# A change to a kernel

A Trainium2 kernel in Tile. Each change is traced through the code before it is run; then its result is given, and at the end why.

## The inputs

The reference program's inputs, by name, type and shape:

~~~text
x: float32 [4096, 256]
adj: float32 [4096, 4096]
L0_gnn_W: float32 [256, 256]
L0_gnn_b: float32 [256]
L0_gnn_a: float32 [8, 64]
L1_gnn_weight: float32 [256, 256]
L1_gnn_bias: float32 [256]
L2_gnn_W1: float32 [64, 256]
L2_gnn_W2: float32 [64, 64]
L2_gnn_W3: float32 [64, 256]
L2_gnn_U1: float32 [2, 256, 256]
L2_gnn_U2: float32 [2, 256, 256]
L2_gnn_ln_g: float32 [256]
L2_gnn_ln_b: float32 [256]
L3_gnn_W: float32 [512, 256]
L3_gnn_b: float32 [256]
~~~

## The kernel

This version passes the check below. Parts that the changes do not touch are left out, as marked.

~~~python
import math
from contextlib import ExitStack
import concourse.bass as bass
import concourse.tile as tile
from concourse import mybir
from concourse._compat import with_exitstack
from concourse.masks import make_identity
F32 = mybir.dt.float32
I32 = mybir.dt.int32
F32R = mybir.dt.float32r
BF16 = mybir.dt.bfloat16
FP8 = mybir.dt.float8e4
# ... lines 13 to 17 left out
PSUM = bass.MemoryType.PSUM
DRAM = bass.MemoryType.DRAM
P = 128
# ... lines 21 to 27 left out
ABOVE = (10.0, 14.0)
# ... lines 29 to 33 left out
    return bass.AP(tensor=v.tensor, offset=v.offset, ap=[[0, P], [1, n]])
class Net:
# ... lines 36 to 38 left out
        self.N, self.D = self.x.shape
        self.NB = self.N // P
        assert self.D == 256 and self.N % 1024 == 0 and self.N <= 4096
        self.rows = lambda a: a.rearrange("(b p) d -> p b d", p=P)
    def constants(self):
        nc = self.nc
        pool = self.ctx.enter_context(self.tc.tile_pool(name="const", bufs=1))
        self.ident = pool.tile([P, P], F32, name="ident")
# ... lines 47 to 52 left out
    def moments(self, pool, src):
        nc = self.nc
        n = src.shape[1]
        stats = pool.tile([P, n, nc.vector.BN_STATS_DIM], F32, name="ln_stats")
        mv = pool.tile([P, n, nc.vector.BN_AGGR_DIM], F32, name="ln_mv")
        rstd = pool.tile([P, n], F32, name="ln_rstd")
        for q in range(n):
            nc.vector.bn_stats(stats[:, q, :], src[:, q, :])
            nc.vector.bn_aggr(mv[:, q, :], stats[:, q, :])
        var = pool.tile([P, n], F32, name="ln_var")
        nc.gpsimd.tensor_scalar_add(var, mv[:, :, 1], EPS)
        nc.gpsimd.tensor_tensor(rstd, var, self.power.to_broadcast([P, n]), ALU.pow)
        return mv, rstd
    def layernorm(self, pool, dst, src, engine=None):
        mv, rstd = self.moments(pool, src)
        for q in range(src.shape[1]):
            (engine or self.nc.vector).tensor_scalar(dst[:, q, :], src[:, q, :], mv[:, q, 0:1], rstd[:, q:q + 1],
                                                     op0=ALU.subtract, op1=ALU.mult)
    def transposed(self, psum, pool, src, name, bufs=2, out=None):
        nc = self.nc
        n = src.shape[1]
        if out is None:
            out = pool.tile([P, 2, n * P], F32, name=name, bufs=bufs)
        for c in range(2):
            ps = psum.tile([P, 512], F32, name="ps_tp")
            for q in range(n):
                nc.tensor.transpose(ps[:, q * P:(q + 1) * P], src[:, q, c * P:(c + 1) * P], self.ident)
            nc.scalar.copy(out[:, c, :], ps[:, :n * P])
        return out
# ... lines 82 to 90 left out
    def split(self, dst, src):
        self.nc.scalar.copy(dst[:, 0, :], src)
        self.nc.vector.tensor_sub(dst[:, 1, :], src, dst[:, 0, :].bitcast(F32))
    def open_x(self):
        pool = self.ctx.enter_context(self.tc.tile_pool(name="x", bufs=1, side="right"))
        self.X = pool.tile([P, self.NB, self.D], F32, name="X")
    def open_split(self):
        pool = self.ctx.enter_context(self.tc.tile_pool(name="split", bufs=1))
        self.XD = pool.tile([P, self.NB, 2, self.D], F32R, name="XD")
    def out_space(self):
        pool = self.ctx.enter_context(self.tc.tile_pool(name="xos", bufs=1, space=DRAM))
        self.xo = pool.tile([self.NB, P, 2, self.D], F32, name="xo")
    def adj_space(self):
        N, NB = self.N, self.NB
        pool = self.ctx.enter_context(self.tc.tile_pool(name="adjs", bufs=1, space=DRAM))
# ... lines 106 to 122 stand in the diff
            na = pool.tile([P, G, self.IT], U8, name="na", bufs=2 * (self.NB // G))
            self.nc.scalar.dma_start(na, self.nad[b * P // self.IT, :, g * G:(g + 1) * G, :])
            nas.append(na)
        return nas
    def adj_pieces(self, pool, nas, b, G=8):
        nc = self.nc
        at = b * P % self.IT
        if at == 0:
            nas[:] = self.bytes_of(pool, b)
        pieces = []
        for g in range(self.NB // G):
            a = pool.tile([P, G, P], F32R, name="adj_piece", bufs=2 * (self.NB // G))
            edges = nas[g][:, :, at:at + P].bitcast(FP8)
            if g % 2:
                nc.scalar.mul(a, edges, 2.0 ** 5)
# ... lines 138 to 141 left out
    def layer0(self):
        nc, tc, NB, D, N = self.nc, self.tc, self.NB, self.D, self.N
        H, C = 8, 32
        C1 = C + 1
        IT = min(1024, N)
        Q = IT // P
        keep = self.ctx.enter_context(tc.tile_pool(name="l0k", bufs=1, space=DRAM))
        self.fits = keep.tile([1, 1], I32, name="fits")
        with ExitStack() as ctx:
            pool = ctx.enter_context(tc.tile_pool(name="l0", bufs=1))
            dram = ctx.enter_context(tc.tile_pool(name="l0d", bufs=1, space=DRAM))
# ... lines 153 to 156 left out
            lpd = dram.tile([H, N], F32, name="lpd")
            def row_logits(t, h, it):
                nc.gpsimd.dma_start(t, bass.AP(tensor=lpd.tensor, offset=lpd.offset + h * N + it * IT, ap=[[0, P], [1, IT]]))
# ... lines 160 to 168 left out
            X, xr = self.X, self.rows(self.x)
            gp = ctx.enter_context(tc.tile_pool(name="l0gm", bufs=1))
            work = ctx.enter_context(tc.tile_pool(name="l0w", bufs=2))
            psum = ctx.enter_context(tc.tile_pool(name="l0ps", bufs=2, space=PSUM))
# ... lines 173 to 248 left out
        with self.tc.If(self.nc.values_load(self.fits, min_val=0, max_val=1) == 0):
            self.general0()
    def factors0(self, wp, ps, both, nlc, fac):
        nc, NB = self.nc, self.NB
# ... lines 253 to 258 left out
        pt = ps.tile([P, 512], F32, name="ps_tp")
# ... lines 260 to 266 left out
        pb = ps.tile([P, 512], F32, name="ps_tp")
# ... lines 268 to 288 left out
    def sums0(self, both, nlc, fac, lpd, nad, zd, gmd, then):
        nc, tc, NB, D, N = self.nc, self.tc, self.NB, self.D, self.N
        H, C = 8, 32
        C1 = C + 1
        W = H * C1
        IT = min(1024, N)
        with ExitStack() as ctx:
            wp = ctx.enter_context(tc.tile_pool(name="l0a", bufs=1))
            work = ctx.enter_context(tc.tile_pool(name="l0aw", bufs=2))
            pre = ctx.enter_context(ExitStack())
            ps = pre.enter_context(tc.tile_pool(name="l0aps", bufs=1, space=PSUM))
# ... lines 300 to 315 left out
            src = wp.tile([P, NB, 2, 2, W], F32R, name="src")
# ... lines 317 to 320 left out
            pt = ps.tile([P, 512], F32, name="ps_sum")
            xr = self.rows(self.x)
            bb = b0.to_broadcast([P, 2, D + 2 * H])
            for b in range(0, NB, 2):
                two = slice(b, b + 2)
# ... lines 326 to 328 left out
                for c in range(2):
                    for q in range(2):
                        at = (2 * c + q) * P
                        nc.tensor.transpose(px[:, at:at + P], x[:, q, c * P:(c + 1) * P], self.ident)
                xT = work.tile([P, 2, 2 * P], F32, name="xT")
# ... lines 334 to 345 left out
                pl = ps.tile([P, 512], F32, name="ps_tp")
# ... lines 347 to 374 left out
            psz = ctx.enter_context(tc.tile_pool(name="l0apz", bufs=4, space=PSUM))
            nc.vector.tensor_copy(self.diagr, self.diag)
            def factored(b):
                v = work.tile([P, H, 2, C1], F32, name="vf")
                part = lambda i, k: src[:, b, i, k].rearrange("p (h c) -> p h c", h=H).bitcast(F32)
# ... lines 380 to 391 left out
            G = 4
            for b in range(0, NB, 2):
                it, i = divmod(b * P, IT)
                pz = [psz.tile([P, 2, 512], F32, name="pz") for _ in range(2)]
# ... lines 396 to 426 left out
    def general0(self):
        nc, tc, NB, D, X = self.nc, self.tc, self.NB, self.D, self.X
        H, C = 8, 32
        C1 = C + 1
        IT = 512
        Q = IT // P
        G = min(8, NB)
        with ExitStack() as ctx:
# ... lines 435 to 443 left out
            with ExitStack() as pre:
                wp = pre.enter_context(tc.tile_pool(name="l0pre", bufs=1))
                ps = pre.enter_context(tc.tile_pool(name="l0ps", bufs=2, space=PSUM))
# ... lines 447 to 455 left out
                for g in range(NB // 4):
                    xT = self.transposed(ps, wp, X[:, 4 * g:4 * g + 4, :], "xT")
# ... lines 458 to 473 left out
            ep = ctx.enter_context(tc.tile_pool(name="l0e", bufs=2))
            ps_bc = ctx.enter_context(tc.tile_pool(name="l0bc", bufs=2, space=PSUM))
            ps_o = ctx.enter_context(tc.tile_pool(name="l0o", bufs=2, space=PSUM))
            ps_t = ctx.enter_context(tc.tile_pool(name="l0t", bufs=1, space=PSUM))
            ps_z = ctx.enter_context(tc.tile_pool(name="l0z", bufs=1, space=PSUM))
            with tc.For_i(0, NB, Q) as i0:
# ... lines 480 to 489 left out
                for q in range(Q):
                    pz = ps_z.tile([P, 512], F32, name="pz")
# ... lines 492 to 499 left out
                def largest(h):
# ... lines 501 to 508 left out
                    pt = ps_t.tile([P, 512], F32, name="pt")
# ... lines 510 to 530 left out
                def attend(h, bc, e0):
                    po = ps_o.tile([C1, IT], F32, name="po")
                    for g in range(NB // 2):
                        e1 = ep.tile([P, 2, IT], F32, name="e1", bufs=3)
                        e2 = ep.tile([P, 2, IT], F32, name="e2", bufs=2)
# ... lines 536 to 550 left out
                    pt = ps_t.tile([P, 512], F32, name="pt")
# ... lines 552 to 561 left out
                ahead = largest(0)
                for h in range(H):
                    now, ahead = ahead, (largest(h + 1) if h + 1 < H else None)
                    attend(h, *now)
                xs = X[:, bass.ds(i0, Q), :]
# ... lines 567 to 573 left out
    def layer1(self):
        nc, tc, NB, D, X = self.nc, self.tc, self.NB, self.D, self.X
        with self.ctx1 as ctx:
            pool, w1, bias, dg = self.pool1, self.weight1, self.bias1, self.diagr
            work = ctx.enter_context(tc.tile_pool(name="l1w", bufs=2))
            psum = ctx.enter_context(tc.tile_pool(name="l1ps", bufs=2, space=PSUM))
            XD = self.XD
            for g in range(NB // 4):
                xT = self.transposed(psum, work, X[:, 4 * g:4 * g + 4, :], "xT")
                for q in range(4):
                    ps = psum.tile([P, 512], F32, name="ps_sup")
                    for c in range(2):
                        nc.tensor.matmul(ps[:, :D], xT[:, c, q * P:(q + 1) * P], w1[:, c, :],
                                         start=(c == 0), stop=(c == 1))
                    self.split(XD[:, 4 * g + q], ps[:, :D])
            pd = psum.tile([P, 512], F32, name="ps_sup")
            for jc in range(NB):
                nc.tensor.matmul(pd, dg[:, jc:jc + 1].to_broadcast([P, P]), XD[:, jc].rearrange("p s d -> p (s d)"),
                                 start=(jc == 0), stop=(jc == NB - 1))
            row = pool.tile([P, D], F32, name="row1")
            nc.vector.tensor_add(row, pd[:, :D], bias)
            nc.vector.tensor_add(row, row, pd[:, D:])
            nas = []
            ahead = self.adj_pieces(work, nas, 0)
            for b in range(NB):
# ... lines 599 to 605 stand in the diff
                                         start=(jc == 0), stop=(jc == NB - 1))
                if b + 1 < NB:
                    ahead = self.adj_pieces(work, nas, b + 1)
                xb = X[:, b:b + 1, :]
                nc.vector.tensor_add(xb[:, 0], xb[:, 0], ps[:, :D])
                nc.vector.tensor_add(xb[:, 0], xb[:, 0], ps[:, D:])
                nc.vector.tensor_add(xb[:, 0], xb[:, 0], row)
                self.layernorm(work, xb, xb)
    def layer2(self):
        nc, tc, NB, D, X, N = self.nc, self.tc, self.NB, self.D, self.X, self.N
        A = 64
        HALF = N // 2
        with ExitStack() as ctx:
            pool = ctx.enter_context(tc.tile_pool(name="l2", bufs=1))
            work = ctx.enter_context(tc.tile_pool(name="l2w", bufs=2))
            psum = ctx.enter_context(tc.tile_pool(name="l2ps", bufs=2, space=PSUM))
# ... lines 622 to 629 stand in the diff
            aw2 = pre[:A, 256:256 + A]
            w1 = pre[:A, 320:576].rearrange("p (c m) -> p c m", c=2)
            for t, w in ((aw1, self.aw1t), (aw3, self.aw3t)):
                nc.scalar.dma_start(t, w.rearrange("(c p) m -> p c m", p=P))
            nc.scalar.dma_start(aw2, self.aw2t)
            for c in range(2):
                pt = psum.tile([P, 512], F32, name="ps_tp")
                nc.tensor.transpose(pt[:A, :P], aw1[:, c, :], self.ident)
                nc.scalar.copy(w1[:, c, :], pt[:A, :P])
# ... lines 639 to 648 stand in the diff
            nc.vector.reciprocal(rdeg, rdeg)
# ... lines 650 to 660 stand in the diff
                nc.vector.memset(cs[:, i:i + 1], v)
            spread = pool.tile([P, NB], F32, name="spread")
            hvar = pool.tile([P, NB], F32, name="hvar")
            qsp = pool.tile([P, NB], F32, name="qsp")
            lnr = pool.tile([P, NB], F32, name="lnr")
            Zs = pool.tile([P, NB], F32, name="Zs")
            above = pool.tile([P, NB], F32, name="above")
            cuts = pool.tile([P, NB], F32, name="cuts")
            hids = pool.tile([P, NB], F32, name="hids")
            ties = pool.tile([P, NB], F32, name="ties")
            M = N // 256
# ... lines 672 to 682 stand in the diff
                nc.scalar.dma_start(xd[b, :, 0, :], X[:, b, :])
            def at(b):
                return bass.ds(b, 1)
            def keys(src):
                ws, qg, qs = es
                kr = ws[:, 0:NB * (A + 1)].rearrange("p (b m) -> p b m", m=A + 1)
                kept = work.tile([P, 2048], F32, name="v", bufs=1)
                mom = kept[:, :2 * A + 1]
                mom1 = kept[:A, 136:265]
                id2 = kept[:A, 272:400].rearrange("p (s m) -> p s m", s=2)
                sums = kept[A:A + 1, 400:528].rearrange("p (s m) -> p s m", s=2)
                for s in range(2):
                    nc.vector.tensor_copy(id2[:, s, :], self.ident[:A, :A])
                nc.vector.tensor_copy(mom1[:, :A], self.ident[:A, :A])
                nc.vector.memset(kr[:, :, A:A + 1], 1.0)
# ... lines 698 to 720 stand in the diff
                nc.vector.tensor_scalar_mul(mom1[:, A:], pm[:A, :A + 1], 1.0 / N)
                nc.vector.tensor_copy(sums[:, 0], pm[A:A + 1, :A])
                nc.vector.tensor_scalar_mul(sums[:, 1], sums[:, 0], -1.0 / N / N)
# ... lines 724 to 732 stand in the diff
                pc = psum.tile([P, 512], F32, name="ps_tp")
                nc.tensor.matmul(pc[:, :A], id2.rearrange("p s m -> p (s m)"), mom1[:, A:2 * A], start=True, stop=True)
                nc.vector.tensor_copy(mom[:, A:2 * A], pc[:, :A])
                return mom, qs, qg
            def spreads(mom, qs, qg):
                for g in range(NB // 4):
# ... lines 739 to 747 stand in the diff
                    nc.scalar.copy(t, pg[:, :, :A])
                    nc.vector.tensor_mul(t, t, pg[:, :, A:])
                    nc.vector.tensor_reduce(hvar[:, 4 * g:4 * g + 4], t, AX.X, ALU.add)
                nc.vector.tensor_scalar_max(hvar, hvar, 1e-6)
# ... lines 752 to 754 left out
                nc.vector.tensor_scalar(hvar, hvar, 0.5, -0.7, op0=ALU.mult, op1=ALU.add)
                nc.vector.tensor_scalar_add(qsp, spread, QUANTILE[-1])
            def product(q, out, **exp):
                e2 = out.rearrange("p (c n) -> p c n", n=1024)
# ... lines 759 to 766 stand in the diff
                    else:
                        nc.scalar.copy(to, pl.rearrange("p s n -> p (s n)"))
            def small(name, n=1, bufs=2):
                return work.tile([P, n], F32, name=name, bufs=bufs)
            def fma(out, x, scale, bias, func=AF.Identity):
                nc.scalar.activation(out, x, func, scale=scale, bias=bias)
                return out
            def evaluate(name, e, c, bufs=2):
                S = small(name, bufs=bufs)
                junk = work.tile([P, N], BF16, name="v", bufs=1)
# ... lines 777 to 784 stand in the diff
                Z = Zs[:, b:b + 1]
                nc.vector.tensor_reduce(Z, zp, AX.X, ALU.add)
                return e
            def guessed(e, b, above):
                Z = Zs[:, b:b + 1]
                t = small("t")
                nc.scalar.activation(t, Z, AF.Ln, scale=(1 - TOP_P) / N)
                fma(t, t, -1.0, hvar[:, b:b + 1], AF.Relu)
                fma(t, t, -1.0, cs[:, 8:9], AF.Relu)
                z = small("z")
                fma(z, t, QUANTILE[0], cs[:, 2:3])
                for k in (3, 4):
                    fma(z, z, t, cs[:, k:k + 1])
                fma(z, z, t, qsp[:, b:b + 1])
                c1 = small("c1", bufs=3)
                nc.scalar.activation(c1, z, AF.Exp, scale=spread[:, b:b + 1])
                nc1 = small("nc1")
                nc.scalar.mul(nc1, c1, -1.0)
                ri = small("ri", bufs=3)
                nc.scalar.activation(z, z, AF.Square)
                fma(ri, z, 0.5, lnr[:, b:b + 1], AF.Exp)
                w = small("w", bufs=3)
                nc.scalar.mul(w, Z, ri)
                nc.scalar.mul(w, w, -TOP_P)
                far = small("far", bufs=3)
                few = small("few")
                fma(few, ri, above, cs[:, 6:7], AF.Relu)
                fma(few, few, 1e9, cs[:, 9:10])
                fma(far, ri, above, cs[:, 10:11], AF.Square)
                fma(far, far, 1.0, few)
                if b < 2:
                    S1 = evaluate("S1", e, c1, bufs=3)
                else:
                    S1 = small("S1", bufs=3)
                    fs = small("fs", 4)
# ... lines 820 to 835 left out
            def nucleus(e, b, c1, c2, S1, g1, ri, w, far, evals):
# ... lines 837 to 839 left out
                def refined(k, S0, g0, c, ri):
# ... lines 841 to 847 left out
                    def now(S):
                        d, to = small(f"d{k}"), small(f"ri{k}")
# ... lines 850 to 903 left out
                nc.vector.tensor_tensor_scan(bef[:, 1:], ones.to_broadcast([P, TOPS]), top, bef[:, 0:1],
                                             op0=ALU.mult, op1=ALU.add)
                tmp = small("tmp", TOPS, 1)
                cut, K = cuts[:, b:b + 1], ties[:, b:b + 1]
                nc.vector.scalar_tensor_tensor(tmp, bef[:, :TOPS], thr, top, op0=ALU.is_ge, op1=ALU.mult)
                nc.vector.tensor_reduce(cut, tmp, AX.X, ALU.max)
                kept = small("kept", TOPS, 1)
                nc.vector.tensor_scalar(kept, bef[:, :TOPS], thr, None, op0=ALU.is_lt)
                nc.vector.scalar_tensor_tensor(tmp, top, cut, kept, op0=ALU.is_equal, op1=ALU.mult, accum_out=K)
                r = small("r")
                nc.vector.tensor_mul(tmp, kept, bef[:, 1:])
                nc.vector.tensor_reduce(r, tmp, AX.X, ALU.max)
                nc.vector.scalar_tensor_tensor(r, Z, 1e-12, r, op0=ALU.mult, op1=ALU.max)
                nc.vector.reciprocal(r, r)
                nxt = small("nxt")
                nc.vector.tensor_scalar(tmp, top, cut, 1e30, op0=ALU.is_le, op1=ALU.mult)
                nc.vector.tensor_tensor(tmp, tmp, top, ALU.max)
                nc.vector.tensor_reduce(nxt, tmp, AX.X, ALU.min)
                nc.vector.tensor_tensor(nxt, nxt, hi, ALU.min)
                nc.vector.tensor_scalar(rest, cand, cut, None, op0=ALU.is_equal)
                with nc.allow_low_precision(reason="counts up to 16"):
                    nc.vector.tensor_reduce(tin[:, b, :], rest.rearrange("p (j k) -> p j k", k=16), AX.X, ALU.add)
                nc.vector.tensor_tensor_scan(tto[:, b, :], ones.to_broadcast([P, T]), tin[:, b, :], 0.0,
                                             op0=ALU.mult, op1=ALU.add)
                edge = small("edge", T)
# ... lines 929 to 934 left out
            def mend(step, e, r):
                row = settled()
                with tc.If(nc.values_load(row[:, NB:], min_val=0, max_val=1) == 0):
                    with tc.For_i(0, NB - 1, 1) as b:
# ... lines 939 to 951 stand in the diff
            def settled():
                ok = work.tile([P, NB], F32, name="okay", bufs=1)
                tmp = work.tile([P, NB], F32, name="okt", bufs=1)
                nc.vector.tensor_scalar(tmp, Zs, 1e30, None, op0=ALU.is_lt)
# ... lines 956 to 967 left out
                nc.vector.tensor_reduce(tmp, tto, AX.X, ALU.max)
                nc.vector.scalar_tensor_tensor(ok, tmp, 0.0, ok, op0=ALU.is_equal, op1=ALU.mult)
                pt = psum.tile([P, 512], F32, name="ps_tp")
                nc.tensor.transpose(pt[:NB, :P], ok, self.ident)
                each = work.tile([NB, 1], F32, name="each", bufs=1)
                nc.vector.tensor_reduce(each, pt[:NB, :P], AX.X, ALU.min)
                pt = psum.tile([P, 512], F32, name="ps_tp")
                nc.tensor.transpose(pt[:1, :NB], each, self.ident[:NB, :NB])
                row = work.tile([1, NB + 1], I32, name="row", bufs=1)
                nc.vector.tensor_copy(row[:, :NB], pt[:1, :NB])
                nc.vector.tensor_reduce(row[:, NB:], pt[:1, :NB], AX.X, ALU.min)
# ... lines 979 to 986 stand in the diff
                nb = work.tile([P, 1], F32, name="nb")
                nc.vector.tensor_reduce(nb, e, AX.X, ALU.max)
                nc.vector.tensor_scalar(nb, nb, -1.0, LOG_LIFT, op0=ALU.mult, op1=ALU.add)
                Z = work.tile([P, 1], F32, name="Z")
                nc.scalar.activation(e, e, AF.Exp, bias=nb, accum_out=Z)
                return e, Z
            def exact_nucleus(e, Z):
                CH = 1024
                thr = work.tile([P, 1], F32, name="thr")
                nc.vector.tensor_scalar_mul(thr, Z, TOP_P)
                junk = work.tile([P, N], BF16, name="v", bufs=1)
# ... lines 998 to 1018 left out
                sums = work.tile([P, N // CH], F32, name="sums")
                before = -1.0
                for c in range(N // CH):
                    ec = e[:, c * CH:(c + 1) * CH]
                    two = work.tile([P, 2, CH], F32, name="v", bufs=1)
                    eq, cnt = two[:, 0, :], two[:, 1, :]
                    nc.vector.tensor_scalar(eq, ec, tf, None, op0=ALU.is_equal)
                    nc.vector.tensor_tensor_scan(cnt, ones.to_broadcast([P, CH]), eq, before, op0=ALU.mult, op1=ALU.add)
                    last = work.tile([P, 1], F32, name="last")
                    nc.vector.tensor_copy(last, cnt[:, CH - 1:CH])
                    before = last
                    nc.vector.scalar_tensor_tensor(eq, cnt, lim[:, 0:1], eq, op0=ALU.is_ge, op1=ALU.mult)
                    nc.vector.scalar_tensor_tensor(ec, ec, tf, ec, op0=ALU.is_ge, op1=ALU.mult)
                    nc.vector.scalar_tensor_tensor(ec, eq, lim[:, 1:2], ec, op0=ALU.mult, op1=ALU.add,
                                                   accum_out=sums[:, c:c + 1])
                r = work.tile([P, 1], F32, name="r")
                nc.vector.tensor_reduce(r, sums, AX.X, ALU.add)
# ... lines 1036 to 1042 stand in the diff
                    for k in range(4):
                        jc = 4 * g + k
# ... lines 1045 to 1107 stand in the diff
                    part = work.tile([P, 2, D], F32R, name="part", bufs=1)
                    self.split(part, pz[:, D:])
                    nc.scalar.dma_start(xfd[at(b)].rearrange("o p s d -> (o p) s d"), part.bitcast(F32))
                nc.scalar.copy(h[:, 0], pz[:, :D])
                nc.scalar.dma_start(xo[at(b), :, 1].rearrange("o p d -> (o p) d"), h[:, 0])
            for step in range(2):
# ... lines 1114 to 1150 stand in the diff
                            ahead3(b - 1, h)
                        mend(step, e, r)
                        n = NB - step
# ... lines 1154 to 1172 stand in the diff
        with ExitStack() as ctx:
            pool = ctx.enter_context(tc.tile_pool(name="l3", bufs=1))
            work = ctx.enter_context(tc.tile_pool(name="l3w", bufs=2))
            psum = ctx.enter_context(tc.tile_pool(name="l3ps", bufs=4, space=PSUM))
            bias = self.load_row(pool, self.b3, "bias3")
            rdeg = pool.tile([P, NB], F32, name="rdeg3")
            nc.vector.tensor_scalar_max(rdeg, self.deg, 1.0)
            nc.vector.reciprocal(rdeg, rdeg)
            out = self.rows(self.out)
            nas = []
            def product(ps, a, jc):
                nc.tensor.matmul(ps, a[jc // G][:, jc % G, :], self.XD[:, jc].rearrange("p s d -> p (s d)"),
                                 start=(jc == 0), stop=(jc == NB - 1))
            def products(b):
                ps = psum.tile([P, 512], F32, name="ps_adj")
                a = pieces.pop(b)
                for jc in range(NB - 1):
                    product(ps, a, jc)
                return b, ps, a
            def close(b, ps, a, done=False):
                if not done:
                    product(ps, a, NB - 1)
                x = work.tile([P, 2, D], F32, name="x", bufs=3)
                nc.scalar.dma_start(x, self.xo[b])
                low = work.tile([P, D], F32, name="low")
                nc.scalar.mul(low, ps[:, D:], rdeg[:, b:b + 1])
                nc.vector.tensor_add(x[:, 1], x[:, 1], bias)
                h = work.tile([P, 1, D], F32, name="h")
                nc.vector.tensor_add(x[:, 1], x[:, 1], low)
                nc.vector.scalar_tensor_tensor(h[:, 0], ps[:, :D], rdeg[:, b:b + 1], x[:, 1], op0=ALU.mult, op1=ALU.add)
                nc.vector.scalar_tensor_tensor(h[:, 0], h[:, 0], 0.0, x[:, 0], op0=ALU.max, op1=ALU.add)
                y = work.tile([P, 1, D], F32, name="y")
                self.layernorm(work, y, h)
                nc.scalar.dma_start(out[:, b, :], y[:, 0])
# ... lines 1207 to 1265 left out
~~~

## The check

Each version is built for the chip and then run in the instruction-level simulator with its race detector on. The run must end, and the outputs must be finite and agree with the reference within bounds. A version can fail by a data race, a semaphore race, a deadlock, NaN or inf, wrong values, a read of memory that it has not written, or a refusal by the build. The simulator fills memory that was never written with NaN and refuses most reads of bytes that still belong to an earlier tile. Tile gives a tile its slot at its first write; tiles of one tag take their slots in the order in which the code first writes them, while other ready work may be reordered; a deadlock over slots is found when the kernel is built. The race detector takes semaphore waits and drains, with what follows from them, as order. Queue order serves between TensorE's matmuls and transposes, except in the row-tile case below; on another engine it does not order a compute instruction's write after an earlier compute instruction's read, whatever the distance. It also counts as data races, when nothing orders them, two engines on one PSUM bank and 32-partition quadrant, reads included; two matmuls from different row tiles of one tiling mode into one bank and quadrant; and two Pool instructions in which different Q7 cores both read or both write the same 16 partitions, the cores being counted from each operand's start partition. A wait on an engine's compute instruction covers its earlier compute instructions. Most reads of SBUF or PSUM bytes last written under another tensor's name are refused, padding included.

## Change 1, to the kernel above

~~~diff
--- before.py
+++ after.py
@@ -106,17 +106,29 @@
         self.IT = min(1024, N)
         self.nad = pool.tile([N // self.IT, P, NB, self.IT], U8, name="nad")
         self.adjs = pool.tile([self.NB, P, self.NB, P], F32, name="adjs")
-    def adj_product(self, pool, ps, b, rhs, bufs=5, G=8, own=None):
+    def keep(self, pool, a, b, g, G=8):
         nc = self.nc
-        if own is not None:
-            nc.tensor.matmul(ps, *own, start=True, stop=False)
+        to = self.adjs[b, :, g * G:(g + 1) * G, :]
+        k = b - g * G
+        if not 0 <= k < G:
+            nc.sync.dma_start(to, a.bitcast(F32))
+            return
+        own = pool.tile([P, P], F32R, name="adj_own")
+        nc.gpsimd.tensor_add(own, a[:, k, :].bitcast(F32), self.ident)
+        nc.sync.dma_start(to[:, k, :], own.bitcast(F32))
+        for part in (slice(0, k), slice(k + 1, G)):
+            if part.start < part.stop:
+                nc.sync.dma_start(to[:, part, :], a[:, part, :].bitcast(F32))
+    def adj_product(self, pool, ps, b, rhs, bufs=3, G=4):
+        nc = self.nc
         for g in range(self.NB // G):
             a = pool.tile([P, G, P], F32R, name="adj_piece", bufs=bufs)
             nc.sync.dma_start(a.bitcast(F32), self.adjs[bass.ds(b, 1), :, g * G:(g + 1) * G, :].rearrange("o p g i -> (o p) g i"))
             for k in range(G):
                 jc = g * G + k
                 nc.tensor.matmul(ps, a[:, k, :], rhs(jc).rearrange("p s d -> p (s d)"),
-                                 start=(jc == 0 and own is None), stop=(jc == self.NB - 1))
+                                 start=(jc == 0), stop=(jc == self.NB - 1))
+            yield
     def bytes_of(self, pool, b, G=8):
         nas = []
         for g in range(self.NB // G):
@@ -599,7 +611,7 @@
                 ps = psum.tile([P, 512], F32, name="ps_adj")
                 now, ahead = ahead, None
                 for g, a in enumerate(now):
-                    nc.sync.dma_start(self.adjs[b, :, g * 8:(g + 1) * 8, :], a.bitcast(F32))
+                    self.keep(work, a, b, g)
                     for k in range(8):
                         jc = g * 8 + k
                         nc.tensor.matmul(ps, a[:, k, :], XD[:, jc].rearrange("p s d -> p (s d)"),
@@ -622,8 +634,8 @@
             ps1 = ctx.enter_context(tc.tile_pool(name="l2ps1", bufs=1, space=PSUM))
             dram = ctx.enter_context(tc.tile_pool(name="l2d", bufs=1, space=DRAM))
             xo = self.xo
-            w3 = pool.tile([P, 2, 2, D], F32, name="w3")
-            wkq = w3[:, 0].rearrange("p k m -> p (k m)").rearrange("p (c s t a) -> p c s t a", c=2, s=2, t=2)
+            wt = pool.tile([P, 2, 2, D], F32, name="wt")
+            wkq = pool.tile([P, 2, 2, A], F32, name="wkq")
             es = [pool.tile([P, 4096], F32, name=f"e{i}") for i in range(3)]
             pre = es[0]
             aw1, aw3 = (pre[:, i * 128:(i + 1) * 128].rearrange("p (c m) -> p c m", c=2) for i in range(2))
@@ -639,10 +651,8 @@
             for c in range(2):
                 pt = psum.tile([P, 512], F32, name="ps_tp")
                 nc.tensor.matmul(pt[:, :A], w1[:, c, :], aw2, start=True, stop=True)
-                for s in range(2):
-                    nc.vector.tensor_copy(wkq[:, c, s, 1 - s, :], pt[:, :A])
-                    nc.vector.tensor_copy(wkq[:, c, s, s, :], aw3[:, c, :])
-            u = pool.tile([P, 2, 2, D], F32, name="u12")
+                nc.vector.tensor_copy(wkq[:, c, 1, :], pt[:, :A])
+                nc.vector.tensor_copy(wkq[:, c, 0, :], aw3[:, c, :])
             affine = pool.tile([P, D], F32, name="affine")
             rdeg = pool.tile([P, NB], F32, name="rdeg")
             nc.vector.tensor_scalar_add(rdeg, self.deg, 1.0)
@@ -650,11 +660,9 @@
             start = pool.tile([P, 2], I32, name="start")
             nc.vector.memset(start[:, 0:1], LEAST_BITS)
             nc.vector.memset(start[:, 1:2], LEAST_BITS | 1 << (FREE_BITS - 1))
-            identr = pool.tile([P, P], F32R, name="identr")
-            nc.vector.tensor_copy(identr, self.ident)
             ones = pool.tile([P, 1], F32, name="ones")
             nc.vector.memset(ones, 1.0)
-            kT = pool.tile([P, HALF], F32, name="kT")
+            kT = pool.tile([P, N], F32R, name="kT")
             consts = [math.log(math.sqrt(2 * math.pi) / N), *QUANTILE, -FEW, 0.5 * N, 14.0, 0.75, 0.5, 400.0]
             cs = pool.tile([P, len(consts)], F32, name="cs")
             for i, v in enumerate(consts):
@@ -672,11 +680,11 @@
             T = N // 512
             tin = pool.tile([P, NB, T], BF16, name="tin")
             tto = pool.tile([P, NB, T], BF16, name="tto")
-            qd = dram.tile([P, N], F32, name="qd")
-            xd = dram.tile([NB, P, 3, D], F32, name="xd")
+            qd = dram.tile([P, 2, N], F32, name="qd")
+            xd = dram.tile([NB, P, 2, D], F32, name="xd")
+            pd = dram.tile([NB, P, D], F32, name="pd")
             xad = dram.tile([NB, P, D], F32, name="xad")
             xfd = dram.tile([NB, P, 2, D], F32, name="xfd")
-            ahead = dram.tile([NB, P, D], F32, name="ahead")
             rowd = dram.tile([1, NB + 1], I32, name="rowd")
             XD = self.XD
             for b in range(NB):
@@ -698,23 +706,24 @@
                 for g in range(NB // 4):
                     xT = qg[:, g % 2 * 1024:g % 2 * 1024 + 1024].rearrange("p (c m) -> p c m", c=2)
                     self.transposed(psum, work, src[:, 4 * g:4 * g + 4, :], None, out=xT)
-                    s, where = g % 2, g // 2 * 512
-                    half, other = slice(s * A, (s + 1) * A), slice((1 - s) * A, (2 - s) * A)
+                    cols = slice(g * 512, (g + 1) * 512)
                     pk = psum.tile([P, 512], F32, name="ps_tp")
                     for c in range(2):
-                        nc.tensor.matmul(pk, wkq[:, c, s].rearrange("p t m -> p (t m)"), xT[:, c, :],
+                        nc.tensor.matmul(pk, wkq[:, c].rearrange("p t m -> p (t m)"), xT[:, c, :],
                                          start=(c == 0), stop=(c == 1))
-                    nc.vector.tensor_copy(kT[half, where:where + 512], pk[half, :])
-                    here = qs[other, g * 512:(g + 1) * 512]
-                    nc.scalar.copy(here, pk[other, :])
+                    nc.vector.tensor_copy(qs[:A, cols], pk[:A, :])
+                    nc.scalar.copy(qs[A:, cols], pk[A:, :])
+                    qp = qg[A:, 2048 + g % 2 * 1024:2048 + g % 2 * 1024 + 1024].rearrange("p (s m) -> p s m", s=2)
+                    nc.scalar.copy(qp[:, 0].bitcast(F32R), pk[A:, :])
+                    nc.vector.tensor_sub(qp[:, 1].bitcast(F32R), qs[A:, cols], qp[:, 0])
                     pr = psum.tile([P, 512], F32, name="ps_tp")
                     for q in range(4):
-                        nc.tensor.transpose(pr[:, q * A:(q + 1) * A], kT[half, where + q * P:where + (q + 1) * P],
-                                            self.ident[half, half])
+                        nc.tensor.transpose(pr[:, q * A:(q + 1) * A], qs[:A, g * 512 + q * P:g * 512 + (q + 1) * P],
+                                            self.ident[:A, :A])
                     nc.vector.tensor_copy(kr[:, 4 * g:4 * g + 4, :A],
                                           pr[:, :4 * A].rearrange("p (q m) -> p q m", q=4))
                     for t in range(2):
-                        nc.sync.dma_start(qd[t * A:(t + 1) * A, g * 512:(g + 1) * 512], here)
+                        nc.sync.dma_start(qd[t * A:(t + 1) * A, :, cols], qp)
                 pm = ps1.tile([P, 512], F32, name="ps_a")
                 for b in range(NB):
                     nc.tensor.matmul(pm[:A + 1, :A + 1], kr[:, b, :], kr[:, b, :], start=(b == 0), stop=(b == NB - 1))
@@ -724,9 +733,12 @@
                 pc = psum.tile([P, 512], F32, name="ps_tp")
                 nc.tensor.matmul(pc[:, :2 * A + 1], id2.rearrange("p s m -> p (s m)"), mom1, start=True, stop=True)
                 nc.vector.tensor_copy(mom, pc[:, :2 * A + 1])
-                for c in range(2):
-                    kc = kT[:, c * HALF // 2:(c + 1) * HALF // 2]
-                    nc.vector.tensor_scalar(kc, kc, mom[:, 2 * A:], None, op0=ALU.subtract)
+                for c in range(N // 1024):
+                    cols = slice(c * 1024, (c + 1) * 1024)
+                    kc = qs[:A, cols]
+                    nc.vector.tensor_scalar(kc, kc, mom[:A, 2 * A:], None, op0=ALU.subtract)
+                    nc.scalar.copy(kT[:A, cols], kc)
+                    nc.vector.tensor_sub(kT[A:, cols], kc, kT[:A, cols].bitcast(F32))
                 pc = psum.tile([P, 512], F32, name="ps_tp")
                 nc.tensor.matmul(pc[:A, :A], sums[:, 0], sums[:, 1], start=True, stop=True)
                 nc.vector.tensor_add(mom1[:, A:2 * A], mom1[:, A:2 * A], pc[:A, :A])
@@ -739,9 +751,7 @@
                     pg = psum.tile([P, 512], F32, name="ps_tp")
                     for q in range(4):
                         b = 4 * g + q
-                        s = b * P // 512 % 2
-                        other = slice((1 - s) * A, (2 - s) * A)
-                        nc.tensor.matmul(pg[:, q * P:(q + 1) * P], qs[other, b * P:(b + 1) * P], mom[other, :P],
+                        nc.tensor.matmul(pg[:, q * P:(q + 1) * P], qs[A:, b * P:(b + 1) * P], mom[A:, :P],
                                          start=True, stop=True)
                     pg = pg.rearrange("p (q m) -> p q m", q=4)
                     t = qg[:, g % 4 * 256:g % 4 * 256 + 256].rearrange("p (q m) -> p q m", q=4)
@@ -759,8 +769,9 @@
                 for c in range(HALF // 512):
                     pl = psum.tile([P, 2, 512], F32, name="ps_logit", bufs=2)
                     for s in range(2):
-                        nc.tensor.matmul(pl[:, s, :], q[s * A:(s + 1) * A, :],
-                                         kT[s * A:(s + 1) * A, c * 512:(c + 1) * 512], start=True, stop=True)
+                        for t in range(2):
+                            nc.tensor.matmul(pl[:, s, :], q[:, t, :], kT[:, (2 * c + s) * 512:(2 * c + s + 1) * 512],
+                                             start=(t == 0), stop=(t == 1))
                     to = e2[:, c]
                     if exp:
                         nc.scalar.activation(to, pl.rearrange("p s n -> p (s n)"), AF.Exp, accum_out=exp["sums"][:, c:c + 1])
@@ -777,8 +788,8 @@
                 nc.vector.scalar_tensor_tensor(junk, e, c, e, op0=ALU.is_ge, op1=ALU.mult, accum_out=S)
                 return S
             def scores(b):
-                q = work.tile([P, P], F32, name="q", bufs=2)
-                nc.sync.dma_start(q, qd[:, b * P:(b + 1) * P])
+                q = work.tile([P, 2, P], F32R, name="q", bufs=2)
+                nc.sync.dma_start(q.bitcast(F32), qd[:, :, b * P:(b + 1) * P])
                 e = es[b % 3][:, :N]
                 zp = small("zp", HALF // 512)
                 product(q, e, sums=zp)
@@ -939,13 +950,10 @@
                         with tc.If(nc.values_load(row[:, at(b)], min_val=0, max_val=1) == 0):
                             e2, Z = exact_scores(b)
                             r2 = exact_nucleus(e2, Z)
-                            dif = work.tile([P, 1, D], F32, name="dif")
-                            diffuse(dif[:, 0], b)
-                            att = work.tile([P, 1, D], F32, name="att", bufs=1)
-                            attention(att[:, 0], e2, r2)
-                            h = close(step, b, (dif, att))
                             if step == 1:
-                                ahead3(b, h)
+                                ahead3(b, close(b, attention(e2), r2, whole(diffusion(step, b))))
+                            else:
+                                store(b, attention(e2), r2)
                     with tc.If(nc.values_load(row[:, NB - 1:NB], min_val=0, max_val=1) == 0):
                         e2, Z = exact_scores(NB - 1, e)
                         nc.vector.tensor_copy(r, exact_nucleus(e2, Z))
@@ -979,8 +987,8 @@
                 nc.sync.dma_start(rowd, row)
                 return rowd
             def exact_scores(b, e=None):
-                q = work.tile([P, P], F32, name="q", bufs=2)
-                nc.sync.dma_start(q, qd[:, bass.ds(b * P, P)])
+                q = work.tile([P, 2, P], F32R, name="q", bufs=2)
+                nc.sync.dma_start(q.bitcast(F32), qd[:, :, bass.ds(b * P, P)])
                 if e is None:
                     e = es[(NB - 2) % 3][:, :N]
                 product(q, e)
@@ -1036,7 +1044,7 @@
                 nc.vector.scalar_tensor_tensor(r, Z, 1e-12, r, op0=ALU.mult, op1=ALU.max)
                 nc.vector.reciprocal(r, r)
                 return r
-            def attention(dst, e, r):
+            def attention(e, beside=iter(())):
                 pa = ps1.tile([P, 512], F32, name="ps_a")
                 for g in range(NB // 4):
                     pt = psum.tile([P, 512], F32, name="ps_tp")
@@ -1045,63 +1053,84 @@
                         nc.tensor.transpose(pt[:, k * P:(k + 1) * P], e[:, jc * P:(jc + 1) * P], self.ident)
                     aT = work.tile([P, 512], F32, name="aT", bufs=2)
                     nc.scalar.copy(aT, pt)
+                    next(beside, None)
                     for k in range(4):
                         jc = 4 * g + k
                         nc.tensor.matmul(pa[:, :D], aT[:, k * P:(k + 1) * P], X[:, jc, :],
                                          start=(jc == 0), stop=(jc == NB - 1))
-                nc.scalar.mul(dst, pa[:, :D], r)
-            def diffuse(dst, b):
+                return pa[:, :D]
+            def diffusion(step, b):
                 pr = ps1.tile([P, 512], F32, name="ps_r")
-                source = XD[:, at(b)].rearrange("p o s d -> p (o s d)")
-                self.adj_product(work, pr, b, lambda jc: XD[:, jc], bufs=5, G=4, own=(identr, source))
-                nc.scalar.mul(dst, pr[:, D:], rdeg[:, at(b)])
-                nc.vector.scalar_tensor_tensor(dst, pr[:, :D], rdeg[:, at(b)], dst, op0=ALU.mult, op1=ALU.add)
-            EARLY = min(6, NB)
-            def diffusion(step, b):
-                dif = work.tile([P, 1, D], F32, name="dif")
-                diffuse(dif[:, 0], b)
+                yield from self.adj_product(work, pr, b, lambda jc: XD[:, jc])
+                dif = work.tile([P, D], F32, name="dif")
+                nc.scalar.mul(dif, pr[:, D:], rdeg[:, at(b)])
+                nc.vector.scalar_tensor_tensor(dif, pr[:, :D], rdeg[:, at(b)], dif, op0=ALU.mult, op1=ALU.add)
+                xb = work.tile([P, 2, D], F32, name="xb", bufs=1)
                 if step == 0:
+                    nc.scalar.dma_start(xb[:, 0], pd[b])
+                    nc.gpsimd.tensor_add(dif, dif, xb[:, 0])
                     part = work.tile([P, 2, D], F32R, name="part", bufs=1)
-                    self.split(part, dif[:, 0])
+                    nc.scalar.copy(part[:, 0, :], dif)
+                    nc.gpsimd.tensor_sub(part[:, 1, :], dif, part[:, 0, :].bitcast(F32))
                     nc.scalar.dma_start(xfd[b], part.bitcast(F32))
-                return dif
-            def terms(dst, src, two):
-                pz = ps1.tile([P, 512], F32, name="ps_r")
-                for i in range(2):
-                    xT = self.transposed(psum, work, two[i], "xT")
-                    for c in range(2):
-                        nc.tensor.matmul(pz[:, :D], xT[:, c, :], u[:, i, c, :],
-                                         start=(i == 0 and c == 0), stop=(i == 1 and c == 1))
-                nc.vector.tensor_add(dst, src, pz[:, :D])
-            def close(step, b, two):
-                n = 1 + step
+                else:
+                    nc.scalar.dma_start(xb, xd[at(b)].rearrange("o p s d -> (o p) s d"))
+                    nc.gpsimd.tensor_add(xb[:, 0], xb[:, 0], dif)
+                return xb
+            def whole(steps):
+                while True:
+                    try:
+                        next(steps)
+                    except StopIteration as end:
+                        return end.value
+            def turned(src):
+                ps = psum.tile([P, 512], F32, name="ps_tp")
+                for c in range(2):
+                    nc.tensor.transpose(ps[:, c * P:(c + 1) * P], src[:, c * P:(c + 1) * P], self.ident)
+                xT = work.tile([P, 2, P], F32, name="xT")
+                nc.scalar.copy(xT.rearrange("p c i -> p (c i)"), ps[:, :2 * P])
+                return xT
+            def weighted(src):
+                xT = turned(src)
+                pz = psum.tile([P, 512], F32, name="ps_tp")
+                for c in range(2):
+                    nc.tensor.matmul(pz, xT[:, c, :], wt[:, c].rearrange("p k m -> p (k m)"),
+                                     start=(c == 0), stop=(c == 1))
+                return pz
+            def project(step, b):
+                pz = weighted(X[:, b, :])
                 xb = work.tile([P, 2, D], F32, name="xb", bufs=1)
-                nc.scalar.dma_start(xb[:, :n], xd[at(b), :, step:step + n].rearrange("o p s d -> (o p) s d"))
+                if step == 0:
+                    self.split(XD[:, b], pz[:, :D])
+                    nc.scalar.copy(xb[:, 0], pz[:, D:])
+                    nc.scalar.dma_start(pd[b], xb[:, 0])
+                    nc.gpsimd.tensor_add(xb[:, 1], X[:, b, :], affine)
+                    nc.scalar.dma_start(xd[b, :, 1, :], xb[:, 1])
+                else:
+                    nc.sync.dma_start(xb[:, 1], xd[b, :, 0, :])
+                    nc.scalar.copy(X[:, b, :], pz[:, :D])
+                    nc.scalar.copy(xb[:, 0], pz[:, D:])
+                    nc.gpsimd.tensor_add(xb[:, 0], xb[:, 0], xb[:, 1])
+                    nc.scalar.dma_start(xd[b, :, 0, :], xb[:, 0])
+            def store(b, pa, r):
+                h = work.tile([P, 1, D], F32, name="h", bufs=2)
+                nc.scalar.mul(h[:, 0], pa, r)
+                nc.scalar.dma_start(xad[at(b)].rearrange("o p d -> (o p) d"), h[:, 0])
+            def close(b, pa, r, xb):
                 h = work.tile([P, 1, D], F32, name="h", bufs=2)
                 hb = h[:, 0]
-                if step == 0:
-                    nc.scalar.dma_start(xad[at(b)].rearrange("o p d -> (o p) d"), two[1][:, 0])
-                    terms(hb, xb[:, 0], two)
-                    nc.scalar.dma_start(xd[at(b), :, 1, :].rearrange("o p d -> (o p) d"), hb)
-                    nc.vector.tensor_add(xb[:, 1], xb[:, 0], affine)
-                    nc.scalar.dma_start(xd[at(b), :, 2, :].rearrange("o p d -> (o p) d"), xb[:, 1])
-                else:
-                    terms(hb, xb[:, 0], two)
-                    mv, rstd = self.moments(work, h)
-                    nc.vector.scalar_tensor_tensor(hb, hb, mv[:, 0, 0:1], affine, op0=ALU.subtract, op1=ALU.mult)
-                    nc.vector.scalar_tensor_tensor(hb, hb, rstd, xb[:, 1], op0=ALU.mult, op1=ALU.add)
-                    mv, rstd = self.moments(work, h)
-                    shift = small("shift")
-                    nc.vector.scalar_tensor_tensor(shift, mv[:, 0, 0:1], -1.0, rstd, op0=ALU.mult, op1=ALU.mult)
-                    fma(hb, hb, rstd, shift)
-                    nc.scalar.dma_start(xo[at(b), :, 0].rearrange("o p d -> (o p) d"), hb)
-                    return h
+                nc.vector.scalar_tensor_tensor(hb, pa, r, xb[:, 0], op0=ALU.mult, op1=ALU.add)
+                mv, rstd = self.moments(work, h)
+                nc.vector.scalar_tensor_tensor(hb, hb, mv[:, 0, 0:1], affine, op0=ALU.subtract, op1=ALU.mult)
+                nc.vector.scalar_tensor_tensor(hb, hb, rstd, xb[:, 1], op0=ALU.mult, op1=ALU.add)
+                mv, rstd = self.moments(work, h)
+                shift = small("shift")
+                nc.vector.scalar_tensor_tensor(shift, mv[:, 0, 0:1], -1.0, rstd, op0=ALU.mult, op1=ALU.mult)
+                fma(hb, hb, rstd, shift)
+                nc.scalar.dma_start(xo[at(b), :, 0].rearrange("o p d -> (o p) d"), hb)
+                return h
             def ahead3(b, h, last=False):
-                pz = ps1.tile([P, 512], F32, name="ps_r")
-                xT = self.transposed(psum, work, h, "xT")
-                for c in range(2):
-                    nc.tensor.matmul(pz, xT[:, c, :], w3[:, c].rearrange("p k m -> p (k m)"),
-                                     start=(c == 0), stop=(c == 1))
+                pz = weighted(h[:, 0])
                 if last:
                     self.split(XD[:, b], pz[:, D:])
                 else:
@@ -1114,37 +1143,29 @@
                 if step == 1:
                     for b in range(0, NB, 4):
                         nc.sync.dma_start(X[:, b:b + 4, :], xad[b:b + 4].rearrange("b p d -> p b d"))
-                for i, ut in enumerate((self.u1t, self.u2t)):
-                    nc.scalar.dma_start(u[:, i], ut[step].rearrange("(c p) m -> p c m", p=P))
+                ut = (self.u1t, self.u2t)[step]
+                for i in range(2):
+                    nc.scalar.dma_start(wt[:, :, i], ut[1 - i].rearrange("(c p) m -> p c m", p=P))
                 nc.scalar.dma_start(affine, row_broadcast((self.ln_b, self.ln_g)[step], D))
                 nc.scalar.preload_act_table_set("natural_log_exp_and_others")
                 found = keys(X)
-                if step == 1:
-                    for k in range(2):
-                        nc.scalar.dma_start(w3[:, :, k], self.w3[k * D:(k + 1) * D].rearrange("(c p) m -> p c m", p=P))
-                if step == 0:
-                    for b in range(NB):
-                        self.split(XD[:, b], X[:, b, :])
                 e = scores(0)
                 spreads(*found)
                 stage = {0: guessed(e, 0, ABOVE[step])}
                 rs = {0: nucleus(*stage[0], evals=1 + step)}
-                difs = {}
-                for k in range(EARLY):
-                    if k in (2, 4):
-                        stage[k // 2] = guessed(scores(k // 2), k // 2, ABOVE[step])
-                    nc.scalar.dma_start(ahead[k], diffusion(step, k)[:, 0])
-                def diffused(b):
-                    if b >= EARLY:
-                        return diffusion(step, b)
-                    dif = work.tile([P, 1, D], F32, name="dif")
-                    nc.sync.dma_start(dif[:, 0], ahead[b])
-                    return dif
-                difs[0] = diffused(0)
                 for b in range(NB):
-                    if b + 1 < NB:
-                        rs[b + 1] = nucleus(*stage[b + 1], evals=1 + step) if b == 0 else None
+                    if b in (NB // 4, NB // 2):
+                        k = 4 * b // NB
+                        stage[k] = guessed(scores(k), k, ABOVE[step])
+                    project(step, b)
+                if step == 1:
+                    for k in range(2):
+                        nc.scalar.dma_start(wt[:, :, k], self.w3[k * D:(k + 1) * D].rearrange("(c p) m -> p c m", p=P))
+                ready = whole(diffusion(step, 0))
+                for b in range(NB):
                     last = b == NB - 1
+                    if b == 0:
+                        rs[1] = nucleus(*stage[1], evals=1 + step)
                     e, r = stage.pop(b)[0], rs.pop(b)
                     if last:
                         if step == 1:
@@ -1154,19 +1175,22 @@
                         for k in range(0, n, 4):
                             to = min(k + 4, n)
                             nc.sync.dma_start(XD[:, k:to].bitcast(F32), xfd[k:to].rearrange("b p s d -> p b s d"))
-                    att = work.tile([P, 1, D], F32, name="att", bufs=1)
-                    attention(att[:, 0], e, r)
+                    beside = iter(()) if last else diffusion(step, b + 1)
+                    pa = attention(e, beside)
                     if step == 1 and 0 < b < NB - 1:
                         ahead3(b - 1, h)
-                    h = close(step, b, (difs.pop(b), att))
+                    if step == 0:
+                        store(b, pa, r)
+                    else:
+                        h = close(b, pa, r, ready)
+                    if not last:
+                        ready = whole(beside)
                     if step == 1 and last:
                         ahead3(b, h, last)
                     if 3 <= b + 2 < NB:
                         stage[b + 2] = guessed(scores(b + 2), b + 2, ABOVE[step])
-                    if b + 1 < NB:
-                        if b:
-                            rs[b + 1] = nucleus(*stage[b + 1], evals=1 + step)
-                        difs[b + 1] = diffused(b + 1)
+                    if 0 < b < NB - 1:
+                        rs[b + 1] = nucleus(*stage[b + 1], evals=1 + step)
     def layer3(self):
         nc, tc, NB, D = self.nc, self.tc, self.NB, self.D
         G = 8
~~~

### Trace

1. The diff, hunk by hunk.
- `keep`: new tile `adj_own`, a Pool add of the identity, DMAs into `self.adjs`. `adj_product` becomes a generator with `bufs=3`, G=4.
- `layer1` calls `self.keep(work, a, b, g)`.
- `w3` becomes `wt`; `wkq` gets its own tile [P,2,2,A]; `u`, `identr` go; `kT` becomes F32R [P,N].
- `qd` becomes [P,2,N], `xd` two planes, `pd` is new, DRAM `ahead` goes.
- `keys`: keys in `qs[:A]`, queries in `qs[A:]`, query split `qp` in `qg[A:, 2048:]`, key split in `kT`.
- `spreads`, `product`, `scores`, `exact_scores` follow the new layout.
- `mend` calls `close(b, attention(e2), r2, whole(diffusion(step, b)))` at step 1, `store` at step 0.
- `attention` returns PSUM and advances `beside`; `diffusion` is a generator returning `xb` (`bufs=1`); new `whole`, `turned`, `weighted`, `project`, `store`; `close` takes `xb`.
- The step loop loads `wt`, projects, and carries `ready` from one trip to the next.

2. Does `keep` write every byte of `adjs`? For b=0, g=0: k=0, so `own` goes to plane 0, `slice(0,0)` is skipped and `slice(1,8)` is written. For b=11, g=1: k=3, parts 0..2 and 4..7 and plane 3. For b=11, g=0: k=11, so the whole piece goes. All 8 planes are covered each time. Pool reads and writes SBUF only, with the same partitions in each core. The piece already holds its values when matmul reads it, and `own` is a separate tile, so the matmul does not see the identity. Closed.

3. Does `wkq` feed the right halves? Index 1 gets `pt`, index 0 gets `aw3`; flattened (t m) gives output partitions 0..63 from `aw3` and 64..127 from `pt`. `qs[:A]` takes keys, `qs[A:]` queries. The transposes read `qs[:A]` with `ident[:A,:A]`, before the centering rewrites `qs[:A]`. For g=0, `qp` sits at `qg` columns 2048..3071; `xT` at 0..1023; for g=1, 3072..4095 and 1024..2047. There is no overlap. The subtraction's two inputs both start at partition 64.

4. Is every byte of `kT` and `q` written? `kT[:A]` and `kT[A:]` are written for c in 0..N/1024-1, which covers N columns. The subtraction's inputs both start at partition 0, so the Trainium skill's VectorE rule on inputs in different quadrants is met; its output starts at 64. `qd` rows 0..63 and 64..127 both receive both planes. `product` reads columns (2c+s)*512, at most N-512 at the start, and the pair t=0,1 shares one bank in one accumulation group: start at t=0, stop at t=1. The two s values lie in different banks. Closed.

5. Does the algebra hold, given that `ut` is now `(self.u1t, self.u2t)[step]`? The old code summed dif1·u1[0] + dif2·u1[1]. At step 0, `wt[:,:,0]` is u1[1] and goes to `XD`; `wt[:,:,1]` is u1[0] and goes to `pd`. So dif becomes A(X u1[1]) + X u1[0], is stored in `xfd`, and is diffused again at step 1. That is the same sum factored. At step 1, `X` becomes att1·u2[1] and att1·u2[0] joins `xd`. The swap is consistent, and `weighted` reads X before `nc.scalar.copy(X[:, b, :], ...)` replaces it.

6. Does the interleaving upset PSUM? `ps_tp` takes 2 banks, `ps_logit` two tiles of 2 banks, `ps_a` and `ps_r` one each: 8. The groups in `ps_a` and `ps_r` interleave, but in separate banks, and the Trainium skill's clearing by a first matmul reaches only the bank written. `ahead3` now uses `ps_tp`, so it does not wait on `ps_r`. `attention` calls `next` NB/4 times and `adj_product` yields NB/4 times, so the code after the loop runs only in `whole`. Closed.

7. Which `xb` tiles exist, in code order, and when is each last read? The tag `xb` in `work` has one slot, shared by `project` and `diffusion`. At step 1 each `project` tile ends with its store. Then `ready = whole(diffusion(step, 0))` writes one, and `close(0, pa, r, ready)` reads it. After that `ready = whole(beside)` writes the next. For a middle trip b=4: `close(4, ...)` reads the tile for 4, then the tile for 5 is written. The order is read, then next write: one slot suffices there.

8. Does the last trip keep this order? With NB=32, trip b=30 ends with `ready = whole(beside)`, which writes xb for block 31 through `nc.scalar.dma_start(xb, ...)` and the Pool add. Its reader is `close(31, pa, r, ready)` in trip 31: `hb` takes `xb[:, 0]`, the second `scalar_tensor_tensor` takes `xb[:, 1]`. Between these, in trip 31, `if last:` runs `mend(step, e, r)`.

9. Does `mend` ask for an `xb`? At step 1 its `tc.If` body traces `whole(diffusion(step, b))`, and that reaches `xb = work.tile([P, 2, D], F32, name="xb", bufs=1)` followed by `nc.scalar.dma_start(xb, xd[at(b)]...)`. This is a first write to a new tile of the tag. The slot still holds the `ready` tile for block 31, which is released only after all its accessors, `close(31, ...)` among them.

10. Can that reader run ahead of the `If`? It multiplies `pa` by `r`. `mend` writes `r` through `nc.vector.tensor_copy(r, exact_nucleus(e2, Z))` and rewrites `e`, both inputs of the later `attention(e, beside)` and `close`. So `close(31)` depends on `mend`, and the write inside `mend` needs `close(31)` to release the slot. A branch being untaken at run time does not help: the `If` is scheduled as a whole and the allocation is made at build.

11. Did the old code meet this? There `xb` was created within `close`, which read it before returning, and the tile carried across `mend` was `dif`, with the pool's two slots: one for block NB-1, one for the copy in `mend`. The new carried tile has only one. At step 0 `mend` goes to `store` and makes no `xb`, so the cycle belongs to step 1.

12. Ranking: no refusal of an operand appears in the printed lines, and `kT`'s growth is offset by the removed `u`, `identr` and two `adj_piece` slots. The `xb` cycle is independent of timing and is met while the kernel is built. The forecast is a deadlock over the single `xb` slot, between the carried `ready` and the repair branch in `mend` at step 1.

Verdict before the run: it deadlocks (chance of passing: 4 in 100).

### Result

The version deadlocked.

~~~text
DeadlockException: Deadlock detected!
Tile xb_46888 (needed by I-46427, BassTileConditionalBlock from kernel.py::948) is waiting for a slot of tag 'xb' (without tag= or offset=, a tile's tag is its name) of pool 'l2w' (bufs=1); all of that tag's slots are held by xb_46251.
If the tiles on a line above must be live at the same time, raise bufs= for their tag or give some of them another tag.
  line 1286, in kernel: with tile.TileContext(nc) as tc:
~~~

## Trying a fix

Steps 7 to 10 already found this fault. `xb_46888` is the repair branch's tile, needed by the conditional block that `mend` opens at line 948; `xb_46251` is the carried `ready` tile of block NB-1, holding the only slot of `l2w` until the last `close`. Carrying `dif`, which has two slots, removes the cycle without more SBUF.

~~~diff
--- before.py
+++ after.py
@@ -1066,6 +1066,6 @@
                 nc.scalar.mul(dif, pr[:, D:], rdeg[:, at(b)])
                 nc.vector.scalar_tensor_tensor(dif, pr[:, :D], rdeg[:, at(b)], dif, op0=ALU.mult, op1=ALU.add)
-                xb = work.tile([P, 2, D], F32, name="xb", bufs=1)
                 if step == 0:
+                    xb = work.tile([P, 2, D], F32, name="xb", bufs=1)
                     nc.scalar.dma_start(xb[:, 0], pd[b])
                     nc.gpsimd.tensor_add(dif, dif, xb[:, 0])
@@ -1074,8 +1074,5 @@
                     nc.gpsimd.tensor_sub(part[:, 1, :], dif, part[:, 0, :].bitcast(F32))
                     nc.scalar.dma_start(xfd[b], part.bitcast(F32))
-                else:
-                    nc.scalar.dma_start(xb, xd[at(b)].rearrange("o p s d -> (o p) s d"))
-                    nc.gpsimd.tensor_add(xb[:, 0], xb[:, 0], dif)
-                return xb
+                return dif
             def whole(steps):
                 while True:
@@ -1117,5 +1114,8 @@
                 nc.scalar.mul(h[:, 0], pa, r)
                 nc.scalar.dma_start(xad[at(b)].rearrange("o p d -> (o p) d"), h[:, 0])
-            def close(b, pa, r, xb):
+            def close(b, pa, r, dif):
+                xb = work.tile([P, 2, D], F32, name="xb", bufs=1)
+                nc.scalar.dma_start(xb, xd[at(b)].rearrange("o p s d -> (o p) s d"))
+                nc.gpsimd.tensor_add(xb[:, 0], xb[:, 0], dif)
                 h = work.tile([P, 1, D], F32, name="h", bufs=2)
                 hb = h[:, 0]
~~~

At the last `mend` of step 1 the carried tile is one `dif`; the branch takes the pool's second `dif` slot, and `xb` is free because each `close` now writes and reads its own. The sums and their order stay the same, and no tile or slot is added, so the space total stays. The risk left is a fault that the build never reached: another tag held across the `If`, or a race or wrong values in the new layout. Chance of passing: 77 in 100.

The patched version passed the check.

The pass confirms that the cycle went with the carried `xb`; the patched version was not run on a chip, and its hunks were not tested apart. It cures the fault. It gives up loading `xd` and adding `dif` on Pool before `close`. The cause's "holding the only slot of `l2w`" is wrong: it is the tag `xb` that has one slot; the pool holds other tags, `dif` with two slots among them.

## Why change 1 failed

The rule is in the message: a tile waits for a slot of its own tag. The block cannot wait out the holder's last reader, since that reader takes data that the block rewrites. Before the change `close` created, filled and read its own `xb`, so none stayed live across `mend`; the carried tile was `dif`, of which the pool gives two.

On a chip. The build stops while the instructions are being ordered, so no program exists and nothing reaches a chip.

The trace in hindsight. Steps 7 to 10 decided it, and the run and the patched version bear them out.

Step 8 is false in two details. It says "the second `scalar_tensor_tensor` takes `xb[:, 1]`"; in `close` it is the third, and the second multiplies by `affine`. It also says that trip b=30 "ends with `ready = whole(beside)`"; after that line the trip still runs `rs[b + 1] = nucleus(*stage[b + 1], evals=1 + step)`, whose printed lines make no `xb`. The lifetime argument stands.

The pass settles for this check the algebra, layouts and space that steps 2 to 6 and 12 accepted. No second fault showed.

To carry over. When a change makes a tile live on from one trip to the next, list every call between its write and its last read, conditional bodies included, that creates a tile of the same tag. If one must finish before that read, the tag needs a free slot beside the one that the carried tile holds, or one of the two tiles needs another tag, or the tile must no longer be carried across that call.
